# A change to a kernel

A Trainium2 kernel in Tile for eight cores. Each change is traced through the code before it is run; then its result is given, and at the end why.

## The inputs

From the reference program:

~~~python
kernel_name = 'mk_recurrent_d2_jaxref_r8_a2236b'
~~~

The reference program's inputs, by name, type and shape, before any split over the cores:

~~~text
L0_attn_x: bfloat16 [32, 256, 128]
L0_attn_A: bfloat16 [32, 32]
L0_attn_Bm: bfloat16 [32, 32]
L0_attn_C: bfloat16 [128, 32]
L0_attn_D: bfloat16 [128]
L0_attn_W_in: bfloat16 [32, 128]
L0_attn_b_in: bfloat16 [32]
L0_ffn_gate_w: bfloat16 [8, 128]
L0_ffn_gate_b: bfloat16 [8]
L0_ffn_w1: bfloat16 [8, 512, 128]
L0_ffn_b1: bfloat16 [8, 512]
L0_ffn_w2: bfloat16 [8, 128, 512]
L0_ffn_b2: bfloat16 [8, 128]
L1_attn_Wqkv_w: bfloat16 [3072, 128]
L1_attn_Wqkv_b: bfloat16 [3072]
L1_attn_Wo_w: bfloat16 [128, 1024]
L1_attn_Wo_b: bfloat16 [128]
L1_attn_ghost: bfloat16 [16]
L1_ffn_Wq: bfloat16 [128, 128]
L1_ffn_bq: bfloat16 [128]
L1_ffn_Wk: bfloat16 [128, 128]
L1_ffn_bk: bfloat16 [128]
L1_ffn_Wv: bfloat16 [128, 128]
L1_ffn_bv: bfloat16 [128]
L1_ffn_Wo: bfloat16 [128, 128]
L1_ffn_bo: bfloat16 [128]
L1_ffn_ln1_g: bfloat16 [128]
L1_ffn_ln1_b: bfloat16 [128]
L1_ffn_ln2_g: bfloat16 [128]
L1_ffn_ln2_b: bfloat16 [128]
L1_ffn_gate_w: bfloat16 [128, 8]
L1_ffn_gate_b: bfloat16 [8]
L1_ffn_W1: bfloat16 [8, 128, 512]
L1_ffn_b1: bfloat16 [8, 512]
L1_ffn_W2: bfloat16 [8, 512, 128]
L1_ffn_b2: bfloat16 [8, 128]
~~~

## The kernel

This version passes the check below. Parts that the changes do not touch are left out, as marked.

~~~python
import numpy as np
import ml_dtypes
import concourse.bass as bass
from concourse import mybir
BF = mybir.dt.bfloat16
F32 = mybir.dt.float32
U32 = mybir.dt.uint32
AF = mybir.ActivationFunctionType
OP = mybir.AluOpType
AX = mybir.AxisListType
BIG = 1.0e30
def input_shard_spec():
    return {"L0_attn_x": (("core_a", "core_b", "hbm"), None, None)}
def _consts():
    bf = ml_dtypes.bfloat16
    c = {}
    c["ident"] = np.eye(128, dtype=np.float32)
    i = np.arange(128)
    c["mqk"] = np.where(i[None, :] > i[:, None], -BIG, 0.0)
    e = np.zeros((128, 16, 128), np.float32)
    for h in range(16):
        r = (h // 8) * 8 + (h % 2) * 4 + (h // 2) % 4
        for o in (0, 16, 64, 80):
            e[o + r, h, :] = 1
    c["esel"] = e.reshape(128, -1)
    names = list(c)
    arr = np.concatenate([c[n] for n in names], axis=1).astype(bf)
    offs, at = {}, 0
    for n in names:
        offs[n] = (at, c[n].shape[1])
        at += c[n].shape[1]
    return arr, offs
def _merge(*streams):
    items = []
    for k, s in enumerate(streams):
        for i, f in enumerate(s):
            items.append(((i + 0.5) / len(s), k, i, f))
    for _, _, _, f in sorted(items, key=lambda t: t[:3]):
        f()
class _U:
    def __init__(self, fn, pe=0.0, act=0.0, dve=0.0, slots=1, deps=(), name=None, flex=0, lat=0.0):
        self.fn, self.pe, self.act, self.dve, self.slots = fn, pe, act, dve, slots
        self.deps, self.name, self.flex, self.lat = deps, name, flex, lat
def _plan(streams, nslots=6, sem=0.2, now=None):
    streams = [list(q) for q in streams if q]
    pos = [0] * len(streams)
    t = {"P": 0.0, "A": 0.0, "V": 0.0}
    ring, k = [0.0] * nslots, 0
    done = dict(now or {})
    names = {u.name for q in streams for u in q if u.name}
    left = [sum(u.pe + max(u.act, u.dve) + u.lat for u in q) for q in streams]
    while any(p < len(q) for p, q in zip(pos, streams)):
        best = None
        for i, q in enumerate(streams):
            if pos[i] == len(q):
                continue
            u = q[pos[i]]
            if any(d in names and d not in done for d in u.deps):
                continue
            st = max([t["P"]] + [done.get(d, 0.0) + sem for d in u.deps] + [ring[(k + n) % nslots] + sem for n in range(u.slots)])
            pe = st + u.pe
            act, dve, pick = u.act, u.dve, ""
            for _ in range(u.flex):
                if max(t["A"], pe) + act + 0.57 <= max(t["V"], pe) + dve + 0.66:
                    act, pick = act + 0.57, pick + "S"
                else:
                    dve, pick = dve + 0.66, pick + "V"
            a0 = max(t["A"], pe + sem) if act else pe
            v0 = max(t["V"], pe + sem) if dve else pe
            cost = (st - t["P"]) + 0.5 * max(a0 - pe, v0 - pe, 0.0) - 0.02 * left[i]
            if best is None or cost < best[0]:
                best = (cost, i, u, st, pe, act, dve, a0, v0, pick)
        _, i, u, st, pe, act, dve, a0, v0, pick = best
        t["P"] = pe
        if act:
            t["A"] = a0 + act
        if dve:
            t["V"] = v0 + dve
        end = max(pe, a0 + act if act else 0, v0 + dve if dve else 0)
        for n in range(u.slots):
            ring[(k + n) % nslots] = end
        k += u.slots
        if u.name:
            done[u.name] = end + u.lat
        left[i] -= u.pe + max(u.act, u.dve) + u.lat
        pos[i] += 1
        if u.flex:
            u.fn(pick)
        else:
            u.fn()
def kernel(tc, ins, outs):
    nc = tc.nc
    I = ins
    V, S, G, T, D = nc.vector, nc.scalar, nc.gpsimd, nc.tensor, nc.sync
    from contextlib import ExitStack
    es = ExitStack()
    with es:
        cp = es.enter_context(tc.tile_pool(name="cp", bufs=1))
        wk = es.enter_context(tc.tile_pool(name="wk", bufs=2))
        ps = es.enter_context(tc.tile_pool(name="ps", bufs=2, space=bass.MemoryType.PSUM))
        def pt(tag, bufs, shape, dt=F32):
            return ps.tile(list(shape), dt, name=tag, tag=tag, bufs=bufs)
        def sb(name, shape, dt=BF, tag=None):
            return cp.tile(list(shape), dt, name=name, tag=tag or name)
        flip = [0]
        def evac(out, in_, eng=None):
            if eng is None:
                eng = "SV"[flip[0] % 2]
                flip[0] += 1
            if eng == "S":
                S.copy(out, in_)
            else:
                V.tensor_copy(out, in_)
        x_sb = sb("x_sb", [128, 8, 128])
        D.dma_start(out=x_sb[:], in_=I["L0_attn_x"][:, :, :].rearrange("b (t p) d -> p (b t) d", p=128))
        arr, offs = _consts()
        cdram = nc.inline_tensor(arr, name="consts")
        cst = sb("cst", [128, arr.shape[1]])
        S.dma_start(out=cst[:, 0:128], in_=cdram[:, 0:128])
        def cc(n):
            a, w = offs[n]
            return cst[:, a:a + w]
        ident = cc("ident")
        gw_n = sb("gw_n", [8, 128])
        D.dma_start(out=gw_n[:], in_=I["L0_ffn_gate_w"][:, :])
        def bload(name, ap, n, eng=None):
            t = sb(name, [128, n])
            (eng or G).dma_start(out=t[:], in_=ap.partition_broadcast(128))
            return t
        w1n = sb("w1n", [128, 8, 4, 128], tag="w1n")
        w2n = sb("w2n", [128, 8, 512])
        def ldw(e0, e1):
            D.dma_start(out=w1n[:, e0:e1], in_=I["L0_ffn_w1"][e0:e1].rearrange("e (p c) d -> p e c d", c=4))
            S.dma_start(out=w2n[:, e0:e1], in_=I["L0_ffn_w2"][e0:e1].rearrange("e d h -> d e h"))
        ldw(0, 2)
        bmn = sb("bmn", [32, 32])
        D.dma_start(out=bmn[:], in_=I["L0_attn_Bm"][:, :])
        win = sb("win", [32, 128])
        D.dma_start(out=win[:], in_=I["L0_attn_W_in"][:, :])
        a0 = sb("a0", [32, 4, 32])
        D.dma_start(out=a0[:], in_=I["L0_attn_A"][:, :].unsqueeze(1).to_broadcast([32, 4, 32]))
        c4 = sb("c4", [128, 4, 32])
        D.dma_start(out=c4[:], in_=I["L0_attn_C"][:, :].unsqueeze(1).to_broadcast([128, 4, 32]))
        b1_0 = sb("b1_0", [128, 8, 4])
        S.dma_start(out=b1_0[:], in_=I["L0_ffn_b1"][:, :].rearrange("e (p c) -> p e c", c=4))
        b2_0 = sb("b2_0", [8, 128])
        S.dma_start(out=b2_0[:], in_=I["L0_ffn_b2"][:, :])
        gb0 = bload("gb0", I["L0_ffn_gate_b"][:], 8)
        iot = sb("iot", [128, 8], F32)
        iot_d = nc.inline_tensor(np.tile(np.arange(8, dtype=np.float32), (128, 1)), name="iot8")
        G.dma_start(out=iot[:], in_=iot_d[:, :])
        bin_ = sb("bin_", [32, 1])
        G.dma_start(out=bin_[:], in_=I["L0_attn_b_in"][:].rearrange("(p o) -> p o", o=1))
        ldw(2, 8)
        wqkvn = sb("wqkvn", [128, 24, 128], tag="wqkvn")
        D.dma_start(out=wqkvn[:], in_=I["L1_attn_Wqkv_w"][:, :].rearrange("(c p) d -> p c d", p=128))
        won = sb("won", [128, 1024], tag="t4")
        D.dma_start(out=won[:], in_=I["L1_attn_Wo_w"][:, :])
        wqk = sb("wqk", [128, 2, 128])
        D.dma_start(out=wqk[:, 0], in_=I["L1_ffn_Wq"][:, :])
        D.dma_start(out=wqk[:, 1], in_=I["L1_ffn_Wk"][:, :])
        wv2 = sb("wv2", [128, 128])
        wo2 = sb("wo2", [128, 128])
        D.dma_start(out=wv2[:], in_=I["L1_ffn_Wv"][:, :])
        D.dma_start(out=wo2[:], in_=I["L1_ffn_Wo"][:, :])
        D.dma_start(out=cst[:, 128:], in_=cdram[:, 128:])
# ... lines 167 to 176 left out
        G.dma_start(out=bqk_n[:], in_=I["L1_attn_Wqkv_b"][0:2048].rearrange("(c p) -> c p", p=128))
# ... lines 178 to 187 left out
        D.dma_start(out=bqp_n[:, :, 0:8], in_=I["L1_ffn_bq"][:].rearrange("(t g r) -> t g r", g=4, r=8))
        D.dma_start(out=bkp_n[:, :, 0:8], in_=I["L1_ffn_bk"][:].rearrange("(t g r) -> t g r", g=4, r=8))
        bv2 = sb("bv2", [128, 1])
        G.dma_start(out=bv2[:], in_=I["L1_ffn_bv"][:].rearrange("(p o) -> p o", o=1))
        bo2 = bload("bo2", I["L1_ffn_bo"][:], 128)
        ln1g = bload("ln1g", I["L1_ffn_ln1_g"][:], 128)
        ln1b = bload("ln1b", I["L1_ffn_ln1_b"][:], 128)
        ln2g = bload("ln2g", I["L1_ffn_ln2_g"][:], 128)
        ln2b = bload("ln2b", I["L1_ffn_ln2_b"][:], 128)
        gw1 = sb("gw1", [128, 8])
        G.dma_start(out=gw1[:], in_=I["L1_ffn_gate_w"][:, :])
        gb1 = bload("gb1", I["L1_ffn_gate_b"][:], 8)
        b1_1 = sb("b1_1", [128, 8, 4])
        D.dma_start(out=b1_1[:], in_=I["L1_ffn_b1"][:, :].rearrange("e (p c) -> p e c", c=4))
        b2_1 = sb("b2_1", [8, 128])
        D.dma_start(out=b2_1[:], in_=I["L1_ffn_b2"][:, :])
        I32 = mybir.dt.int32
        def rsqrt(var, n, name):
            ve = wk.tile([128, n], F32, name="ve_" + name)
            V.tensor_scalar(ve[:], var, 1e-5, None, OP.add)
            y = wk.tile([128, n], F32, name="y_" + name)
            a = wk.tile([128, n], F32, name="a_" + name)
            V.tensor_scalar(a[:].bitcast(I32), ve[:].bitcast(I32), 1, None, OP.logical_shift_right)
            V.tensor_scalar(y[:].bitcast(I32), a[:].bitcast(I32), -1.0, float(0x5F3759DF), OP.mult, OP.add)
            V.tensor_scalar(ve[:], ve[:], -0.5, None, OP.mult)
            for _ in range(3):
                V.tensor_tensor(a[:], y[:], y[:], OP.mult)
                V.tensor_tensor(a[:], a[:], ve[:], OP.mult)
                V.scalar_tensor_tensor(y[:], a[:], 1.5, y[:], OP.add, OP.mult)
            return y
        def stats(src, name, n):
            st = wk.tile([128, n, 6], F32, name="st_" + name)
            mv = wk.tile([128, n, 2], F32, name="mv_" + name)
            for t in range(n):
                V.bn_stats(st[:, t], src(t))
                V.bn_aggr(mv[:, t], st[:, t])
            return mv, rsqrt(mv[:, :, 1], n, name)
        def transposes(src, n, dst, p, eng=None):
            for t in range(n):
                T.transpose(p[:, t * 128:t * 128 + 128], src(t), ident)
            evac(dst, p[:, 0:n * 128], eng)
        def topk(lg, n, name):
            mx = wk.tile([128, n, 8], F32, name="mx" + name)
            ix = wk.tile([128, n, 8], U32, name="ix" + name)
            for t in range(n):
                V.max(mx[:, t], lg[:, t])
                V.max_index(ix[:, t], mx[:, t], lg[:, t])
            ixf = wk.tile([128, n, 2], F32, name="ixf" + name)
            V.tensor_copy(ixf[:], ix[:, :, 0:2])
            return mx, ixf
        def combT(cm, n, o, p, name):
            cb = wk.tile([128, n, 8], BF, name="cb" + name)
            V.tensor_copy(cb[:], cm)
            for t in range(n):
                T.transpose(p[0:8, t * 128:t * 128 + 128], cb[:, t], ident)
            V.tensor_copy(o, p[0:8, 0:n * 128])
        def bank(shape=(128, 512), dt=F32):
            return pt("B", 6, shape, dt)
        def bankh():
            return bank((128, 1024), BF)
        def med(shape=(128, 512), dt=F32):
            return pt("med", 1, shape, dt)
        def medh():
            return med((128, 1024), BF)
        def pom(shape=(128, 512), dt=F32):
            return pt("po", 1, shape, dt)
        w1T = sb("w1T", [128, 8, 4, 128])
        w2T = sb("w2T", [128, 8, 4, 128])
        def prep_l0(e):
            p = bankh()
            w2v = w2n[:, e].rearrange("d (p c) -> d c p", c=4)
            for c in range(4):
                T.transpose(p[:, c * 128:c * 128 + 128], w1n[:, e, c], ident)
            for c in range(4):
                T.transpose(p[:, 512 + c * 128:640 + c * 128], w2v[:, c], ident)
            V.tensor_copy(w1T[:, e].rearrange("p c h -> p (c h)"), p[:, 0:512])
            S.copy(w2T[:, e].rearrange("p c h -> p (c h)"), p[:, 512:1024])
        wqkvT = sb("wqkvT_", [128, 3072])
        woT = sb("woT", [128, 8, 128])
        def prep_l1(k):
            if k < 3:
                transposes(lambda c: wqkvn[:, k * 8 + c], 8, wqkvT[:, k * 1024:k * 1024 + 1024], bankh(), "S")
            else:
                transposes(lambda c: won[:, c * 128:c * 128 + 128], 8, woT[:].rearrange("p c h -> p (c h)"), bankh(), "S")
        mv0, rs0 = stats(lambda t: x_sb[:, t], "l0", 8)
        xn0 = sb("xn0", [128, 8, 128], tag="t1")
        for t in range(8):
            V.tensor_scalar(xn0[:, t], x_sb[:, t], mv0[:, t, 0:1], rs0[:, t:t + 1], OP.subtract, OP.mult)
        xnT = sb("xnT", [128, 1024], tag="t2")
        transposes(lambda t: xn0[:, t], 8, xnT[:], bankh(), "S")
        prep_l0(0)
        xT = sb("xT", [128, 1024], tag="t3")
        transposes(lambda t: x_sb[:, t], 8, xT[:], medh(), "S")
        gm = wk.tile([8, 1], F32, name="gm")
        V.reduce_sum(gm[:], gw_n[:], axis=AX.X)
        gc = wk.tile([8, 128], F32, name="gc", bufs=1)
        V.tensor_scalar(gm[:], gm[:], 1.0 / 128, None, OP.mult)
        V.tensor_scalar(gc[:], gw_n[:], gm[:, 0:1], None, OP.subtract)
        ghl = sb("ghl", [8, 2, 128])
        V.tensor_copy(ghl[:, 0], gc[:])
        V.tensor_tensor(ghl[:, 1], gc[:], ghl[:, 0], OP.subtract)
        gT = sb("gT", [128, 16])
        p = medh()
# ... lines 291 to 296 left out
        lg0 = wk.tile([128, 8, 16], F32, name="lg0s", bufs=1)
        V.tensor_copy(lg0[:], lgp)
        lg = wk.tile([128, 8, 8], F32, name="lg0")
        V.tensor_tensor(lg[:], lg0[:, :, 0:8], lg0[:, :, 8:16], OP.add)
        V.tensor_tensor(lg[:], lg[:], rs0[:].unsqueeze(2).to_broadcast([128, 8, 8]), OP.mult)
        V.tensor_tensor(lg[:], lg[:], gb0[:].unsqueeze(1).to_broadcast([128, 8, 8]), OP.add)
        def iotb(n):
            return iot[:].unsqueeze(1).to_broadcast([128, n, 8])
        _, ixf = topk(lg, 8, "0")
# ... lines 306 to 311 left out
        st = {}
# ... lines 313 to 360 left out
        def ssm_s(l):
            hb = st["hb"]
            p = med()
            sh = 4 ** l
            src, dst = hb[l % 2], hb[(l + 1) % 2]
            T.matmul(p[:, 0:256], lhsT=ident, rhs=src[:, 192:448], start=True, stop=False)
            for j in range(3):
                o = 192 - sh * (j + 1)
                T.matmul(p[:, 0:256], lhsT=st["lv"][l][j], rhs=src[:, o:o + 256], start=False, stop=(j == 2))
            V.tensor_copy(dst[:, 192:448], p[:, 0:256])
        accs0 = sb("accs0", [128, 8, 128], F32, tag="accs")
        b2s0 = sb("b2s0", [128, 8, 128], F32, tag="x2")
        cmi = sb("cmi", [128, 8, 8], I32)
        G.tensor_copy(cmi[:], cm0[:])
        def moe0_b2():
            for hf in range(2):
                p = bank()
                for t in range(4):
                    tt = hf * 4 + t
                    T.matmul(p[:, t * 128:t * 128 + 128], lhsT=cT0[:, tt * 128:tt * 128 + 128], rhs=b2_0[:], start=True, stop=True)
                evac(b2s0[:, hf * 4:hf * 4 + 4].rearrange("p a b -> p (a b)"), p[:], "S")
        def moe0(hf):
            us = []
            sl = slice(hf * 4, hf * 4 + 4)
            def hh(pick, e, k):
                if k == 0:
                    st["h0", hf, e] = wk.tile([128, 4, 512], BF, name="h0", tag="zA", bufs=3)
                hT = st["h0", hf, e]
                for j in range(2):
                    c = 2 * k + j
                    p = bank()
                    T.matmul(p[:], lhsT=w1T[:, e, c], rhs=xnT[:, hf * 512:hf * 512 + 512], start=True, stop=True)
                    if pick[j] == "V":
                        V.tensor_scalar(hT[:, c], p[:], b1f0[:, e, c:c + 1], 0.0, OP.add, OP.max)
                    else:
                        S.activation(hT[:, c], p[:], AF.Relu, bias=b1f0[:, e, c:c + 1])
            def yy(e):
                hT = st["h0", hf, e]
                p = bank()
                for t in range(4):
                    for c in range(4):
                        T.matmul(p[:, t * 128:t * 128 + 128], lhsT=hT[:, c, t * 128:t * 128 + 128], rhs=w2T[:, e, c], start=(c == 0), stop=(c == 3))
                V.copy_predicated(accs0[:, sl], cmi[:, sl, e:e + 1].to_broadcast([128, 4, 128]), p[:].rearrange("p (a b) -> p a b", a=4))
                if e == 7:
                    V.tensor_tensor(accs0[:, sl], accs0[:, sl], b2s0[:, sl], OP.add)
            for e in range(8):
                us.append(_U(lambda ch, e=e: hh(ch, e, 0), pe=0.53, flex=2, slots=2, deps=(f"prep{e}",)))
                if e:
                    us.append(_U(lambda e=e: yy(e - 1), pe=1.1, dve=0.6))
                us.append(_U(lambda ch, e=e: hh(ch, e, 1), pe=0.53, flex=2, slots=2))
            us.append(_U(lambda: yy(7), pe=1.1, dve=1.2, name=f"moe0{hf}"))
            return us
        ssm = [ssm_a] + [lambda l=l: ssm_p(l) for l in range(4)] + [lambda l=l: ssm_s(l) for l in range(4)]
        prep_l0(1)
        moe0_b2()
        preps = [_U(lambda e=e: prep_l0(e), pe=0.6, dve=0.33, act=0.48, name=f"prep{e}") for e in range(2, 8)]
        preps += [_U(lambda k=k: prep_l1(k), pe=0.6, act=0.9) for k in range(4)]
        costs = [(0.6, 1.5)] + [(0.6, 0.8)] * 4 + [(0.6, 0.33)] * 4
        su = [_U(f, pe=c[0], dve=c[1], deps=("" if n == 0 else f"ssm{n - 1}",), name=f"ssm{n}", lat=1.0, slots=0) for n, (f, c) in enumerate(zip(ssm, costs))]
        _plan([moe0(0), preps, su])
        b1f1 = sb("b1f1", [128, 8, 4], F32)
        G.tensor_copy(b1f1[:], b1_1[:])
        x1 = sb("x1", [128, 8, 128], F32)
        def silu_half(f, sv, xin, dst):
            th = wk.tile([128, 4, 128], F32, name="th", tag="th", bufs=1)
            S.activation(th[:], f, AF.Tanh, scale=0.5)
            V.scalar_tensor_tensor(th[:], th[:], 1.0, f, OP.add, OP.mult)
            V.tensor_tensor(th[:], sv, th[:], OP.mult)
            V.scalar_tensor_tensor(dst, th[:], 0.5, xin, OP.mult, OP.add)
        bqkT = sb("bqkT", [128, 16], F32)
        bpT = sb("bpT", [128, 8], F32)
        p = medh()
        T.transpose(p[:, 0:16], bqk_n[:], cc("ident")[0:16, 0:16])
        T.transpose(p[:, 16:20], bqp_n[:].rearrange("p a b -> p (a b)"), cc("ident")[0:4, 0:4])
        T.transpose(p[:, 20:24], bkp_n[:].rearrange("p a b -> p (a b)"), cc("ident")[0:4, 0:4])
        V.tensor_copy(bqkT[:], p[:, 0:16])
        V.tensor_copy(bpT[:], p[:, 16:24])
        p = med()
# ... lines 439 to 441 left out
        cb2 = sb("cb2", [128, 128], F32)
        V.tensor_tensor(cb2[:], p[:, 0:128], bo2[:], OP.add)
        xnf = sb("xnf", [128, 8, 128], F32, tag="wqkvn")
        xnb = sb("xnb", [128, 8, 128], tag="t4")
        x1T = sb("x1T", [128, 1024], tag="t3")
        def trans(hf):
            sl = slice(hf * 4, hf * 4 + 4)
            p = med()
            for t in range(4):
                tt = hf * 4 + t
                b, o = tt // 2, 192 + (tt % 2) * 128
                T.matmul(p[:, t * 128:t * 128 + 128], lhsT=ones1[:], rhs=dbc[0:1, :], start=True, stop=False)
                T.matmul(p[:, t * 128:t * 128 + 128], lhsT=st["hb"][0][:, o:o + 128], rhs=st["cT4"][:, b], start=False, stop=True)
            silu_half(accs0[:, sl], p[:].rearrange("p (a b) -> p a b", a=4), x_sb[:, sl], x1[:, sl])
            mv1, rs1 = stats(lambda t: x1[:, hf * 4 + t], "l1", 4)
            for t in range(4):
                tt = hf * 4 + t
                V.tensor_scalar(xnb[:, tt], x1[:, tt], mv1[:, t, 0:1], rs1[:, t:t + 1], OP.subtract, OP.mult)
            for t in range(4):
                tt = hf * 4 + t
                G.tensor_scalar(xnf[:, tt], x1[:, tt], mv1[:, t, 0:1], rs1[:, t:t + 1], OP.subtract, OP.mult)
            transposes(lambda t: xnb[:, hf * 4 + t], 4, x1T[:, hf * 512:hf * 512 + 512], medh(), "S")
            G.tensor_tensor(xnf[:, sl], xnf[:, sl], ln1b[:].unsqueeze(1).to_broadcast([128, 4, 128]), OP.add)
        trans(0)
        va2 = sb("va2", [128, 8, 16, 10])
        G.memset(va2[:, :, :, 8:9], 1.0)
        def evac_b(out, in_, bias, eng):
            if eng == "S":
                S.activation(out, in_, AF.Identity, bias=bias)
            else:
                V.tensor_scalar(out, in_, bias, None, OP.add)
        def qkp(hf):
            us = []
            if hf == 0:
                us.append(_U(lambda: st.update(qp=sb("qp", [128, 4, 1024], tag="w1T"), kp=sb("kp", [128, 4, 1024], tag="w2T")), slots=0, deps=("moe01",)))
            sl = slice(hf * 512, hf * 512 + 512)
            def qk(w, dst, bo, t2, pick):
                dst = st[dst]
                for i in range(2):
                    t4 = 2 * t2 + i
                    p = bank()
                    T.matmul(p[:], lhsT=w[:, 4 * t4:4 * t4 + 4].rearrange("p a b -> p (a b)"), rhs=x1T[:, sl], start=True, stop=True)
                    evac_b(dst[:, t4, sl], p[:], bpT[:, bo + t4:bo + t4 + 1], pick[i])
            def vv():
                p = bank()
                for t in range(4):
                    tt = hf * 4 + t
                    T.matmul(p[:, t * 128:t * 128 + 128], lhsT=x1T[:, tt * 128:tt * 128 + 128], rhs=wv2[:], start=True, stop=True)
                V.tensor_copy(va2[:, hf * 4:hf * 4 + 4].rearrange("p t h r -> p (t h) r")[:, :, 0:8], p[:].rearrange("p (x r) -> p x r", r=8))
            for t2 in range(2):
                us.append(_U(lambda ch, t2=t2: qk(wqp, "qp", 0, t2, ch), pe=0.53, flex=2, slots=2, deps=(f"x1T{hf}", "moe01")))
                us.append(_U(lambda ch, t2=t2: qk(wkp, "kp", 4, t2, ch), pe=0.53, flex=2, slots=2))
            us.append(_U(vv, pe=0.3, dve=0.6, name=f"qkp{hf}"))
            return us
        qT = sb("qT", [128, 8, 1024])
        kT = sb("kT", [128, 8, 1024])
        va = sb("va", [128, 8, 16, 66])
        G.memset(va[:, :, :, 64:65], 1.0)
        def qkv(hf):
            us = []
            sl = slice(hf * 512, hf * 512 + 512)
            def qk(j, pick):
                dst, c2 = (qT, kT)[j % 2], j // 2
                for i in range(2):
                    w = (j % 2) * 8 + c2 * 2 + i
                    p = bank()
                    T.matmul(p[:], lhsT=wqkvT[:, w * 128:w * 128 + 128], rhs=x1T[:, sl], start=True, stop=True)
                    evac_b(dst[:, c2 * 2 + i, sl], p[:], bqkT[:, w:w + 1], pick[i])
            def vv(t):
                tt = hf * 4 + t
                for i in range(2):
                    p = bank()
                    T.matmul(p[:], lhsT=x1T[:, tt * 128:tt * 128 + 128], rhs=wqkvT[:, 2048 + i * 512:2560 + i * 512], start=True, stop=True)
                    V.tensor_tensor(va[:, tt, 8 * i:8 * i + 8, 0:64], p[:].rearrange("p (h r) -> p h r", r=64), bv1[:, 512 * i:512 * i + 512].rearrange("p (h r) -> p h r", r=64), OP.add)
            for t in range(4):
                us.append(_U(lambda ch, t=t: qk(2 * t, ch), pe=0.53, flex=2, slots=2, deps=(f"x1T{hf}",)))
# ... lines 518 to 524 left out
        def att_max():
            for b in range(4):
                nm = wk.tile([128, 2, 16], F32, name="nm2")
# ... lines 528 to 535 left out
                nmb = wk.tile([128, 2, 16], BF, name="nm2b")
# ... lines 537 to 540 left out
                mt = wk.tile([16, 256], BF, name="mt2", bufs=1)
# ... lines 542 to 550 left out
        def att_t(b, t4):
            if t4 == 0:
                st["po"] = pom((128, 2, 16, 10))
            po = st["po"]
            z2 = wk.tile([128, 2, 2, 512], BF, name="z2", tag="zA", bufs=3)
            p = [bank((128, 2, 256)) for _ in range(4)]
            for kt in range(2):
                k0 = b * 256 + kt * 128
                for g in range(4):
                    T.matmul(p[g][:, kt], lhsT=ks(t4, g)[:, k0:k0 + 128], rhs=qs(t4, g)[:, b * 256:b * 256 + 256], start=True, stop=True)
            for g in range(4):
                exps.append(S.activation(z2[:, g // 2, g % 2], p[g][:].rearrange("p a b -> p (a b)"), AF.Exp, scale=float(r8)))
            for g in range(4):
                h = 4 * t4 + g
                for qt in range(2):
                    for kt in range(2):
                        o = kt * 256 + qt * 128
                        T.matmul(po[:, qt, h, 0:9], lhsT=z2[:, g // 2, g % 2, o:o + 128], rhs=va2[:, b * 2 + kt, h, 0:9], start=(kt == 0), stop=(kt == 1))
            if t4 < 3:
                return
            rr = wk.tile([128, 2, 16], F32, name="rr2")
            V.tensor_copy(chk[:, 0, b].rearrange("p (a h) -> p a h", a=2), po[:, :, :, 8])
            V.reciprocal(rr[:].rearrange("p a h -> p (a h)"), chk[:, 0, b])
            at = wk.tile([128, 2, 16, 8], BF, name="at2")
            V.tensor_tensor(at[:].rearrange("p a b r -> p (a b) r"), po[:].rearrange("p a b r -> p (a b) r")[:, :, 0:8], rr[:].rearrange("p a b -> p (a b)").unsqueeze(2).to_broadcast([128, 32, 8]), OP.mult)
            transposes(lambda qt: at[:, qt].rearrange("p h r -> p (h r)"), 2, attT[:, b * 256:b * 256 + 256], medh(), "V")
        def ln_res(src, g_, resb, dst, t0, name):
            mv, rs = stats(lambda t: src[:, t], name, 4)
            for t in range(4):
                V.scalar_tensor_tensor(src[:, t], src[:, t], mv[:, t, 0:1], g_[:], OP.subtract, OP.mult)
                V.scalar_tensor_tensor(dst[:, t0 + t], src[:, t], rs[:, t:t + 1], resb[:, t0 + t], OP.mult, OP.add)
        def ln1(hf):
            t0 = hf * 4
            if "x2" not in st:
                st["x2"] = sb("x2", [128, 8, 128], F32)
                st["x2T"] = sb("x2T", [128, 1024], tag="t2")
                st["cT1"] = sb("cT1", [8, 1024], tag="cT0")
            x2, x2T, cT1 = st["x2"], st["x2T"], st["cT1"]
            ao = wk.tile([128, 4, 128], F32, name="ao", tag="sv", bufs=1)
            p = med()
            for t in range(4):
                tt = t0 + t
                T.matmul(p[:, t * 128:t * 128 + 128], lhsT=attT[:, tt * 128:tt * 128 + 128], rhs=wo2[:], start=True, stop=True)
            V.tensor_tensor(ao[:], p[:].rearrange("p (a b) -> p a b", a=4), cb2[:].unsqueeze(1).to_broadcast([128, 4, 128]), OP.add)
            ln_res(ao, ln1g, xnf, x2, t0, "a")
            sl = slice(t0, t0 + 4)
            x2h = wk.tile([128, 4, 128], BF, name="x2h", bufs=1)
            x2l = wk.tile([128, 4, 128], BF, name="x2l", bufs=1)
            V.tensor_copy(x2h[:], x2[:, sl])
            V.tensor_tensor(x2l[:], x2[:, sl], x2h[:], OP.subtract)
            G.tensor_tensor(x2[:, sl], x2[:, sl], ln2b[:].unsqueeze(1).to_broadcast([128, 4, 128]), OP.add)
            x2lT = wk.tile([128, 512], BF, name="x2lT", bufs=1)
            transposes(lambda t: x2h[:, t], 4, x2T[:, t0 * 128:t0 * 128 + 512], medh(), "V")
            transposes(lambda t: x2l[:, t], 4, x2lT[:], medh(), "V")
            lgp = med((128, 4, 8))
            for t in range(4):
                T.matmul(lgp[:, t], lhsT=x2T[:, (t0 + t) * 128:(t0 + t) * 128 + 128], rhs=gw1[:], start=True, stop=False)
                T.matmul(lgp[:, t], lhsT=x2lT[:, t * 128:t * 128 + 128], rhs=gw1[:], start=False, stop=True)
            lg = wk.tile([128, 4, 8], F32, name="lg1")
            V.tensor_tensor(lg[:], lgp[:], gb1[:].unsqueeze(1).to_broadcast([128, 4, 8]), OP.add)
            mx, ixf = topk(lg, 4, "1")
            pe = wk.tile([128, 4, 8], F32, name="pe1")
            V.tensor_tensor(pe[:], mx[:], mx[:, :, 0:1].to_broadcast([128, 4, 8]), OP.subtract)
            exps.append(S.activation(pe[:], pe[:], AF.Exp))
            sm = wk.tile([128, 4], F32, name="sm1")
            V.reduce_sum(sm[:], pe[:], axis=AX.X)
            V.reciprocal(sm[:], sm[:])
            c2 = wk.tile([128, 4, 8], F32, name="c21")
            V.tensor_tensor(pe[:], pe[:], sm[:].unsqueeze(2).to_broadcast([128, 4, 8]), OP.mult)
            cm = cm1[:, sl]
            V.tensor_tensor(cm, iotb(4), ixf[:, :, 0:1].to_broadcast([128, 4, 8]), OP.is_equal)
            V.tensor_tensor(cm, cm, pe[:, :, 0:1].to_broadcast([128, 4, 8]), OP.mult)
            V.tensor_tensor(c2[:], iotb(4), ixf[:, :, 1:2].to_broadcast([128, 4, 8]), OP.is_equal)
            V.tensor_tensor(c2[:], c2[:], pe[:, :, 1:2].to_broadcast([128, 4, 8]), OP.mult)
            V.tensor_tensor(cm, cm, c2[:], OP.add)
            combT(cm, 4, cT1[:, t0 * 128:t0 * 128 + 512], medh(), "1")
        sv1 = sb("sv1", [128, 8, 128], F32)
        hq = lambda c, par: qT[64 * par:64 * par + 64, c]
        hk = lambda c, par: kT[64 * par:64 * par + 64, c]
        ztile = {}
        def g_max(b, g):
            B0 = b * 256
            nm = wk.tile([128, 2, 2, 2, 4], F32, name="nm1", bufs=1)
            for half in range(2):
                for qt in range(2):
                    for m in range(qt + 1):
# ... lines 637 to 641 left out
                        for i in range(ni):
                            for par in range(2):
                                c = half * 4 + m * ni + i
                                T.matmul(p[par][:, i], lhsT=hq(c, par)[:, B0 + qt * 128:B0 + qt * 128 + 128], rhs=hk(c, par)[:, B0:B0 + kw], start=False, stop=(i == ni - 1), skip_group_check=True)
                        for par in range(2):
                            V.tensor_reduce(nm[:, qt, half, par, m * ni:m * ni + ni], p[par][:], AX.X, OP.max, negate=True)
            nhl = wk.tile([128, 2, 2, 64], BF, name="nhl", bufs=1)
            V.memset(nhl[:], 0.0)
# ... lines 650 to 652 left out
            for dup in range(2):
                V.tensor_tensor(nhl[:, :, dup, 16:32], nmv, nhl[:, :, 0, 0:16], OP.subtract)
            g["mt"] = wk.tile([128, 256], BF, name="mt1", bufs=1)
            transposes(lambda qt: nhl[:, qt].rearrange("p a b -> p (a b)"), 2, g["mt"][:], bankh(), "V")
        def g_exp(b, g, slow=False):
            B0 = b * 256
            us = []
            def one(half, kt, m):
                qw = 256 - 128 * kt
                ni = 2 * (kt + 1)
                key = (half, kt)
                if key not in g:
                    if kt == 0:
                        g[key] = wk.tile([128, 2, 4, 256], BF, name="z0", tag="z0", bufs=4)
                    else:
                        g[key] = wk.tile([128, 2, 4, 128], BF, name="z1", tag="z1", bufs=3)
                z = g[key]
                p = [bank((128, ni, qw)) for _ in range(2)]
                for i in range(ni):
                    c = half * 4 + m * ni + i
                    for par in range(2):
                        T.matmul(p[par][:, i], lhsT=hk(c, par)[:, B0 + kt * 128:B0 + kt * 128 + 128], rhs=hq(c, par)[:, B0 + 128 * kt:B0 + 256], start=True, stop=not slow)
                    for par in range(2):
                        if slow:
                            T.matmul(p[par][:, i], lhsT=cc("esel")[64 * par:64 * par + 64, (2 * c + par) * 128:(2 * c + par) * 128 + 128], rhs=g["mt"][64 * par:64 * par + 64, 128 * kt:256], start=False, stop=True)
                for par in range(2):
                    exps.append(S.activation(z[:, par, m * ni:m * ni + ni], p[par][:], AF.Exp, scale=0.125))
                if (m + 1) * ni == 4:
                    zz = z[:].rearrange("p a i q -> p (a i) q")[:, :, 0:128]
                    G.affine_select(zz, zz, pattern=[[0, 8], [1, 128]], compare_op=OP.is_ge, fill=0.0, base=0, channel_multiplier=-1)
                    if kt == 1 and not slow:
                        g["zm", half] = zm = wk.tile([128, 2, 4, 128], BF, name="zm", tag="zm", bufs=2)
                        V.tensor_tensor(zm[:], g[half, 0][:, :, :, 128:256], z[:], OP.max)
            for half in range(2):
                for kt in range(2):
                    for m in range(2 - kt):
                        us.append(lambda half=half, kt=kt, m=m: one(half, kt, m))
            return us
        def g_zmax(b, g, slow=False):
            us = []
            def one(qt):
                if "gm" not in g:
                    g["gm"] = wk.tile([128, 2, 16], F32, name="gm1", bufs=2)
                perm = lambda v: v.rearrange("p (f i r) -> p f r i", f=2, r=2)
                if slow:
                    V.tensor_copy(g["gm"][:, qt], ghost[:])
                    return
                for half in range(2):
                    p = bank((128, 8, 128), BF)
                    for k in range(8):
                        src = g[half, 0][:, k // 4, k % 4, 0:128] if qt == 0 else g["zm", half][:, k // 4, k % 4]
                        T.transpose(p[:, k], src, ident)
                    V.tensor_reduce(chk[:, 1, b, qt * 16 + half * 8:qt * 16 + half * 8 + 8], p[:], AX.X, OP.max)
                em = chk[:, 1, b, qt * 16:qt * 16 + 16].rearrange("p (f r i) -> p f r i", f=2, r=2)
                V.tensor_tensor(perm(g["gm"][:, qt]), em, perm(ghost[:]), OP.mult)
            for qt in range(2):
                us.append(lambda qt=qt: one(qt))
            return us
        def g_av(b, g):
            us = []
            def one(qt, part):
                if part == 0:
                    g["ob"] = wk.tile([128, 16, 64], BF, name="ob", bufs=1)
# ... lines 716 to 718 left out
                for h in range(h0, h1):
                    half, par, i = h // 8, h % 2, (h // 2) % 4
                    o = p[:, h - h0]
                    z0, z1 = g[(half, 0)], g[(half, 1)]
                    if qt == 0:
                        T.matmul(o, lhsT=z0[:, par, i, 0:128], rhs=va[:, 2 * b, h, 0:65], start=True, stop=True)
                    else:
                        T.matmul(o, lhsT=z0[:, par, i, 128:256], rhs=va[:, 2 * b, h, 0:65], start=True, stop=False)
                        T.matmul(o, lhsT=z1[:, par, i], rhs=va[:, 2 * b + 1, h, 0:65], start=False, stop=True)
                rc = wk.tile([128, 6], F32, name="rc")
                n = h1 - h0
                V.tensor_tensor(rc[:, 0:n], p[:, :, 64], g["gm"][:, qt, h0:h1], OP.add)
                V.reciprocal(rc[:, 0:n], rc[:, 0:n])
                V.tensor_tensor(ob[:, h0:h1], p[:, :, 0:64], rc[:, 0:n].unsqueeze(2).to_broadcast([128, n, 64]), OP.mult)
                if part < 2:
                    return
                oT = wk.tile([128, 8, 128], BF, name="oT", bufs=1)
                transposes(lambda c: ob[:, 2 * c:2 * c + 2].rearrange("p a b -> p (a b)"), 8, oT[:].rearrange("p a b -> p (a b)"), medh(), "V")
                p = med()
                for c in range(8):
                    T.matmul(p[:, 0:128], lhsT=oT[:, c], rhs=woT[:, c], start=(c == 0), stop=(c == 7))
                V.tensor_tensor(sv1[:, 2 * b + qt], p[:, 0:128], bo1[:], OP.add)
            for qt in range(2):
                for part in range(3):
                    us.append(lambda qt=qt, part=part: one(qt, part))
            return us
        w1v = lambda e, c: st["w1b"][:].rearrange("d e (p c) -> d e c p", c=4)[:, e, c]
        f1 = {}
        def moe1(hf):
            us = []
            t0 = hf * 4
            def beg():
                if not f1:
                    f1a = sb("f1a", [128, 8, 128], F32, tag="accs")
                    f1.update({0: f1a[:, 0:4], 1: f1a[:, 4:8]})
                p = bank()
                for t in range(4):
                    tt = t0 + t
                    T.matmul(p[:, t * 128:t * 128 + 128], lhsT=st["cT1"][:, tt * 128:tt * 128 + 128], rhs=b2_1[:], start=True, stop=True)
                V.tensor_copy(f1[hf].rearrange("p a b -> p (a b)"), p[:])
            def hh(e, k):
                if k == 0:
                    st["h1", hf, e] = wk.tile([128, 4, 512], BF, name="h1", tag="zA", bufs=3)
                hT = st["h1", hf, e]
                for j in range(2):
                    c = 2 * k + j
                    p = bank()
                    T.matmul(p[:], lhsT=w1v(e, c), rhs=st["x2T"][:, t0 * 128:t0 * 128 + 512], start=True, stop=True)
                    gl.append(S.activation(hT[:, c], p[:], AF.Gelu, bias=b1f1[:, e, c:c + 1]))
            def yy(e):
                hT = st["h1", hf, e]
                p = bank()
                for t in range(4):
                    for c in range(4):
                        T.matmul(p[:, t * 128:t * 128 + 128], lhsT=hT[:, c, t * 128:t * 128 + 128], rhs=st["w2b"][:, e, c], start=(c == 0), stop=(c == 3))
                for t in range(4):
                    V.scalar_tensor_tensor(f1[hf][:, t], p[:, t * 128:t * 128 + 128], cm1[:, t0 + t, e:e + 1], f1[hf][:, t], OP.mult, OP.add)
            us.append(beg)
            for e in range(8):
                us.append(lambda e=e: hh(e, 0))
                us.append(lambda e=e: hh(e, 1))
                if e:
                    us.append(lambda e=e: yy(e - 1))
            us.append(lambda: yy(7))
            return us
        gl = []
        evs = []
        def fin1(hf):
            sl = slice(hf * 4, hf * 4 + 4)
            ff = wk.tile([128, 4, 128], F32, name="ff", tag="sv", bufs=1)
            mv, rs = stats(lambda t: f1[hf][:, t], "b", 4)
            for t in range(4):
                V.scalar_tensor_tensor(f1[hf][:, t], f1[hf][:, t], mv[:, t, 0:1], ln2g[:], OP.subtract, OP.mult)
                V.scalar_tensor_tensor(ff[:, t], f1[hf][:, t], rs[:, t:t + 1], st["x2"][:, hf * 4 + t], OP.mult, OP.add)
            if "xo" not in st:
                st["xo"] = sb("xo", [128, 8, 128], tag="t4")
            xo = st["xo"]
            silu_half(ff[:], sv1[:, sl], x1[:, sl], xo[:, sl])
            every = nc.dram_tensor(f"every{hf}", [8, 128, 512], BF)
            with tc.collective(replica_groups=[list(range(8))], shared_outs=[every[:, :, :]], sems=1) as cl:
                (recv,) = cl.sems
                cl.remote_dma_broadcast_einops(every[:, :, :], xo[:, sl].rearrange("p t d -> p (t d)"), remote_sem=recv, repeat="R p f -> S R p f")
                cl.wait_inc(recv, 16, acquire=[every[:, :, :]])
            of = outs[0][:, :, :].rearrange("(r b) (t p) d -> r p (b t) d", r=8, p=128)
            for r in range(8):
                D.dma_start(out=of[r][:, sl], in_=every[r].rearrange("p (t d) -> p t d", d=128))
        LIM = 1.0e25
        gst = [dict() for _ in range(4)]
        def load_w1():
            st["w1b"] = w1b = sb("w1b", [128, 8, 512], tag="w1n")
            st["w2b"] = w2b = sb("w2b", [128, 8, 4, 128], tag="w2n")
            D.dma_start(out=w1b[:], in_=I["L1_ffn_W1"][:].rearrange("e d f -> d e f"))
            D.dma_start(out=w2b[:], in_=I["L1_ffn_W2"][:].rearrange("e (p c) d -> p e c d", c=4))
        load_w1()
        sA, sB, sC = [], [], []
        for hf in range(2):
            sA += qkp(hf)
            sB += qkv(hf)
            for b in (2 * hf, 2 * hf + 1):
                for t in range(4):
                    sA.append(_U(lambda b=b, t=t: att_t(b, t), pe=0.9, act=1.9, dve=1.2 if t == 3 else 0, slots=4, deps=(f"qkp{hf}",), name=f"att{b}{t}"))
                for n, f in enumerate(g_exp(b, gst[b])):
                    sB.append(_U(f, pe=0.45, act=0.95, dve=0.6 if n % 3 == 2 else 0, slots=2, deps=(f"qkv{hf}",), name=f"exp{b}{n}", lat=1.3))
                for n, f in enumerate(g_zmax(b, gst[b])):
                    sC.append(_U(f, pe=1.1, dve=2.4, slots=2, deps=(f"exp{b}5",), name=f"zm{b}{n}"))
                if b < 3:
                    for n, f in enumerate(g_av(b, gst[b])):
                        sC.append(_U(f, pe=0.4 + (n % 3 == 2) * 1.7, dve=0.6 + (n % 3 == 2) * 0.8, deps=(f"zm{b}1",)))
            sA.append(_U(lambda hf=hf: ln1(hf), pe=1.0, dve=6.0, slots=0, deps=(f"att{2 * hf + 1}3",), name=f"ln{hf}", lat=4.0))
        t1 = [_U(lambda: trans(1), pe=0.6, dve=5.0, slots=0, deps=("moe01",), name="x1T1", lat=3.0)]
        _plan([moe0(1), t1, sA, sB, sC], now={"x1T0": 9.0})
        mm = wk.tile([128, 2], F32, name="mm", bufs=1)
        V.reduce_max(mm[:, 0:1], chk[:].rearrange("p a b c -> p (a b c)"), axis=AX.X)
        V.tensor_reduce(mm[:, 1:2], chk[:].rearrange("p a b c -> p (a b c)"), AX.X, OP.min)
        mmb = wk.tile([128, 2], BF, name="mmb", bufs=1)
        V.tensor_copy(mmb[:], mm[:])
        p = bankh()
        for k in range(2):
            T.transpose(p[0:1, k * 128:k * 128 + 128], mmb[:, k:k + 1], ident)
        m1 = wk.tile([1, 2], F32, name="m1", bufs=1)
        V.tensor_reduce(m1[:, 0:1], p[0:1, 0:128], AX.X, OP.max)
        V.tensor_reduce(m1[:, 1:2], p[0:1, 128:256], AX.X, OP.min)
        V.tensor_scalar(m1[:, 0:1], m1[:, 0:1], LIM, None, OP.is_lt)
        flag = wk.tile([1, 1], mybir.dt.int32, name="flag", bufs=1)
        V.tensor_scalar(m1[:, 1:2], m1[:, 1:2], 1.0 / LIM, m1[:, 0:1], OP.is_gt, OP.mult)
        V.tensor_scalar(flag[:], m1[:, 1:2], 0.0, None, OP.is_equal)
        _merge(moe1(0), g_av(3, gst[3]))
        rv = nc.values_load(flag[0:1, 0:1], min_val=0, max_val=1)
        with tc.If(rv != 0):
            att_max()
            for b in range(4):
# ... lines 850 to 855 left out
                g_max(b, g)
                for u in g_exp(b, g, True) + g_zmax(b, g, True) + g_av(b, g):
                    u()
            for u in moe1(0):
                u()
        sN = moe1(1)
        for u in sN[:4]:
            u()
        fin1(0)
        for u in sN[4:]:
            u()
        fin1(1)
~~~

## The check

Each version is built for the chip and then run in the instruction-level simulator with its race detector on. The run must end, and the outputs must be finite and agree with the reference within bounds. A version can fail by a data race, a semaphore race, a deadlock, NaN or inf, wrong values, a read of memory that it has not written, or a refusal by the build. The simulator fills memory that was never written with NaN and refuses most reads of bytes that still belong to an earlier tile. Tile gives a tile its slot at its first write; tiles of one tag take their slots in the order in which the code first writes them, while other ready work may be reordered; a deadlock over slots is found when the kernel is built.

## Change 1, to the kernel above

~~~diff
--- before.py
+++ after.py
@@ -41,10 +41,10 @@
     def __init__(self, fn, pe=0.0, act=0.0, dve=0.0, slots=1, deps=(), name=None, flex=0, lat=0.0):
         self.fn, self.pe, self.act, self.dve, self.slots = fn, pe, act, dve, slots
         self.deps, self.name, self.flex, self.lat = deps, name, flex, lat
-def _plan(streams, nslots=6, sem=0.2, now=None):
+def _plan(streams, nslots=6, sem=0.2, now=None, dve0=0.0):
     streams = [list(q) for q in streams if q]
     pos = [0] * len(streams)
-    t = {"P": 0.0, "A": 0.0, "V": 0.0}
+    t = {"P": 0.0, "A": 0.0, "V": dve0}
     ring, k = [0.0] * nslots, 0
     done = dict(now or {})
     names = {u.name for q in streams for u in q if u.name}
@@ -112,7 +112,8 @@
             else:
                 V.tensor_copy(out, in_)
         x_sb = sb("x_sb", [128, 8, 128])
-        D.dma_start(out=x_sb[:], in_=I["L0_attn_x"][:, :, :].rearrange("b (t p) d -> p (b t) d", p=128))
+        for hf in range(2):
+            (D, S)[hf].dma_start(out=x_sb[:, 4 * hf:4 * hf + 4], in_=I["L0_attn_x"][2 * hf:2 * hf + 2, :, :].rearrange("b (t p) d -> p (b t) d", p=128))
         arr, offs = _consts()
         cdram = nc.inline_tensor(arr, name="consts")
         cst = sb("cst", [128, arr.shape[1]])
@@ -210,7 +211,7 @@
             V.tensor_scalar(a[:].bitcast(I32), ve[:].bitcast(I32), 1, None, OP.logical_shift_right)
             V.tensor_scalar(y[:].bitcast(I32), a[:].bitcast(I32), -1.0, float(0x5F3759DF), OP.mult, OP.add)
             V.tensor_scalar(ve[:], ve[:], -0.5, None, OP.mult)
-            for _ in range(3):
+            for _ in range(2):
                 V.tensor_tensor(a[:], y[:], y[:], OP.mult)
                 V.tensor_tensor(a[:], a[:], ve[:], OP.mult)
                 V.scalar_tensor_tensor(y[:], a[:], 1.5, y[:], OP.add, OP.mult)
@@ -269,13 +270,17 @@
                 transposes(lambda c: wqkvn[:, k * 8 + c], 8, wqkvT[:, k * 1024:k * 1024 + 1024], bankh(), "S")
             else:
                 transposes(lambda c: won[:, c * 128:c * 128 + 128], 8, woT[:].rearrange("p c h -> p (c h)"), bankh(), "S")
-        mv0, rs0 = stats(lambda t: x_sb[:, t], "l0", 8)
+        rs0 = wk.tile([128, 8], F32, name="rs0", bufs=1)
         xn0 = sb("xn0", [128, 8, 128], tag="t1")
-        for t in range(8):
-            V.tensor_scalar(xn0[:, t], x_sb[:, t], mv0[:, t, 0:1], rs0[:, t:t + 1], OP.subtract, OP.mult)
         xnT = sb("xnT", [128, 1024], tag="t2")
-        transposes(lambda t: xn0[:, t], 8, xnT[:], bankh(), "S")
-        prep_l0(0)
+        for hf in range(2):
+            mv0, rsh = stats(lambda t: x_sb[:, 4 * hf + t], "l0", 4)
+            for t in range(4):
+                V.tensor_scalar(xn0[:, 4 * hf + t], x_sb[:, 4 * hf + t], mv0[:, t, 0:1], rsh[:, t:t + 1], OP.subtract, OP.mult)
+            G.tensor_copy(rs0[:, 4 * hf:4 * hf + 4], rsh[:])
+            transposes(lambda t: xn0[:, 4 * hf + t], 4, xnT[:, 512 * hf:512 * hf + 512], bankh(), "S")
+            if hf == 0:
+                prep_l0(0)
         xT = sb("xT", [128, 1024], tag="t3")
         transposes(lambda t: x_sb[:, t], 8, xT[:], medh(), "S")
         gm = wk.tile([8, 1], F32, name="gm")
@@ -421,8 +426,8 @@
         b1f1 = sb("b1f1", [128, 8, 4], F32)
         G.tensor_copy(b1f1[:], b1_1[:])
         x1 = sb("x1", [128, 8, 128], F32)
-        def silu_half(f, sv, xin, dst):
-            th = wk.tile([128, 4, 128], F32, name="th", tag="th", bufs=1)
+        def silu_gate(f, sv, xin, dst, n):
+            th = wk.tile([128, n, 128], F32, name=f"th{n}", bufs=1 if n == 4 else 2)
             S.activation(th[:], f, AF.Tanh, scale=0.5)
             V.scalar_tensor_tensor(th[:], th[:], 1.0, f, OP.add, OP.mult)
             V.tensor_tensor(th[:], sv, th[:], OP.mult)
@@ -452,7 +457,7 @@
                 b, o = tt // 2, 192 + (tt % 2) * 128
                 T.matmul(p[:, t * 128:t * 128 + 128], lhsT=ones1[:], rhs=dbc[0:1, :], start=True, stop=False)
                 T.matmul(p[:, t * 128:t * 128 + 128], lhsT=st["hb"][0][:, o:o + 128], rhs=st["cT4"][:, b], start=False, stop=True)
-            silu_half(accs0[:, sl], p[:].rearrange("p (a b) -> p a b", a=4), x_sb[:, sl], x1[:, sl])
+            silu_gate(accs0[:, sl], p[:].rearrange("p (a b) -> p a b", a=4), x_sb[:, sl], x1[:, sl], 4)
             mv1, rs1 = stats(lambda t: x1[:, hf * 4 + t], "l1", 4)
             for t in range(4):
                 tt = hf * 4 + t
@@ -682,7 +687,7 @@
                     G.affine_select(zz, zz, pattern=[[0, 8], [1, 128]], compare_op=OP.is_ge, fill=0.0, base=0, channel_multiplier=-1)
                     if kt == 1 and not slow:
                         g["zm", half] = zm = wk.tile([128, 2, 4, 128], BF, name="zm", tag="zm", bufs=2)
-                        V.tensor_tensor(zm[:], g[half, 0][:, :, :, 128:256], z[:], OP.max)
+                        G.tensor_tensor(zm[:], g[half, 0][:, :, :, 128:256], z[:], OP.max)
             for half in range(2):
                 for kt in range(2):
                     for m in range(2 - kt):
@@ -783,25 +788,26 @@
             return us
         gl = []
         evs = []
-        def fin1(hf):
-            sl = slice(hf * 4, hf * 4 + 4)
-            ff = wk.tile([128, 4, 128], F32, name="ff", tag="sv", bufs=1)
-            mv, rs = stats(lambda t: f1[hf][:, t], "b", 4)
-            for t in range(4):
-                V.scalar_tensor_tensor(f1[hf][:, t], f1[hf][:, t], mv[:, t, 0:1], ln2g[:], OP.subtract, OP.mult)
-                V.scalar_tensor_tensor(ff[:, t], f1[hf][:, t], rs[:, t:t + 1], st["x2"][:, hf * 4 + t], OP.mult, OP.add)
+        def fin1(q):
+            hf, k = q // 2, q % 2
+            sl = slice(q * 2, q * 2 + 2)
+            f = f1[hf][:, 2 * k:2 * k + 2]
+            ff = wk.tile([128, 2, 128], F32, name="ff", bufs=2)
+            mv, rs = stats(lambda t: f[:, t], "b", 2)
+            for t in range(2):
+                V.scalar_tensor_tensor(f[:, t], f[:, t], mv[:, t, 0:1], ln2g[:], OP.subtract, OP.mult)
+                V.scalar_tensor_tensor(ff[:, t], f[:, t], rs[:, t:t + 1], st["x2"][:, q * 2 + t], OP.mult, OP.add)
             if "xo" not in st:
                 st["xo"] = sb("xo", [128, 8, 128], tag="t4")
             xo = st["xo"]
-            silu_half(ff[:], sv1[:, sl], x1[:, sl], xo[:, sl])
-            every = nc.dram_tensor(f"every{hf}", [8, 128, 512], BF)
-            with tc.collective(replica_groups=[list(range(8))], shared_outs=[every[:, :, :]], sems=1) as cl:
+            silu_gate(ff[:], sv1[:, sl], x1[:, sl], xo[:, sl], 2)
+            every = nc.dram_tensor(f"every{q}", [8, 2, 128, 128], BF)
+            with tc.collective(replica_groups=[list(range(8))], shared_outs=[every[:, :, :, :]], sems=1) as cl:
                 (recv,) = cl.sems
-                cl.remote_dma_broadcast_einops(every[:, :, :], xo[:, sl].rearrange("p t d -> p (t d)"), remote_sem=recv, repeat="R p f -> S R p f")
-                cl.wait_inc(recv, 16, acquire=[every[:, :, :]])
-            of = outs[0][:, :, :].rearrange("(r b) (t p) d -> r p (b t) d", r=8, p=128)
-            for r in range(8):
-                D.dma_start(out=of[r][:, sl], in_=every[r].rearrange("p (t d) -> p t d", d=128))
+                cl.remote_dma_broadcast_einops(every[:, :, :, :], xo[:, sl], remote_sem=recv, repeat="R p t d -> S R t p d")
+                cl.wait_inc(recv, 16, acquire=[every[:, :, :, :]])
+            of = outs[0][:, :, :].rearrange("(r b) s d -> b r (s d)", r=8)
+            D.dma_start(out=of[q], in_=every[:, :, :, :].rearrange("r t p d -> r (t p d)"))
         LIM = 1.0e25
         gst = [dict() for _ in range(4)]
         def load_w1():
@@ -818,7 +824,7 @@
                 for t in range(4):
                     sA.append(_U(lambda b=b, t=t: att_t(b, t), pe=0.9, act=1.9, dve=1.2 if t == 3 else 0, slots=4, deps=(f"qkp{hf}",), name=f"att{b}{t}"))
                 for n, f in enumerate(g_exp(b, gst[b])):
-                    sB.append(_U(f, pe=0.45, act=0.95, dve=0.6 if n % 3 == 2 else 0, slots=2, deps=(f"qkv{hf}",), name=f"exp{b}{n}", lat=1.3))
+                    sB.append(_U(f, pe=0.5, act=0.95, slots=2, deps=(f"qkv{hf}",), name=f"exp{b}{n}", lat=3.5))
                 for n, f in enumerate(g_zmax(b, gst[b])):
                     sC.append(_U(f, pe=1.1, dve=2.4, slots=2, deps=(f"exp{b}5",), name=f"zm{b}{n}"))
                 if b < 3:
@@ -826,7 +832,7 @@
                         sC.append(_U(f, pe=0.4 + (n % 3 == 2) * 1.7, dve=0.6 + (n % 3 == 2) * 0.8, deps=(f"zm{b}1",)))
             sA.append(_U(lambda hf=hf: ln1(hf), pe=1.0, dve=6.0, slots=0, deps=(f"att{2 * hf + 1}3",), name=f"ln{hf}", lat=4.0))
         t1 = [_U(lambda: trans(1), pe=0.6, dve=5.0, slots=0, deps=("moe01",), name="x1T1", lat=3.0)]
-        _plan([moe0(1), t1, sA, sB, sC], now={"x1T0": 9.0})
+        _plan([moe0(1), t1, sA, sB, sC], now={"x1T0": 10.0}, dve0=6.0)
         mm = wk.tile([128, 2], F32, name="mm", bufs=1)
         V.reduce_max(mm[:, 0:1], chk[:].rearrange("p a b c -> p (a b c)"), axis=AX.X)
         V.tensor_reduce(mm[:, 1:2], chk[:].rearrange("p a b c -> p (a b c)"), AX.X, OP.min)
@@ -862,6 +868,10 @@
         for u in sN[:4]:
             u()
         fin1(0)
-        for u in sN[4:]:
+        for u in sN[4:8]:
             u()
         fin1(1)
+        for u in sN[8:]:
+            u()
+        fin1(2)
+        fin1(3)
~~~

### Trace

1. The diff, in order.
 - `_plan`: new argument `dve0` seeds the model's V clock. It touches no memory.
 - `x_sb` load: two DMAs, on D and S, each covering four of eight columns.
 - `rsqrt`: two Newton rounds instead of three.
 - Layer-0 norm: per-half stats, a new `rs0` tile [128,8] F32 filled by G, two half transposes through tag B, and `prep_l0(0)` between them.
 - `silu_gate`: tiles `th4` (1 buffer) and `th2` (2 buffers) replace tag `th`.
 - `zm`: the max moves from V to G.
 - `fin1(q)`: quarters, `ff` with two buffers, four DRAM tensors `every0..3`, four collectives, one output DMA each.
 - Plan costs: `lat=3.5`, no dve on exp units, `now` 10.0, `dve0=6.0`.
 - Tail: `fin1(1)` after `sN[4:8]`, and `fin1(2)` and `fin1(3)` last.

2. Input load. hf=0 writes `x_sb[:, 0:4]` from batches 0:2, and hf=1 writes `x_sb[:, 4:8]` from 2:4. With 256 rows per batch, `(b t)` gives 2*2 = 4 columns, equal to the slice. Together they cover 0..7 once. Each reader of the tile gets its waits from Tile, whichever queue carries the load. Closed.

3. `rsqrt` with two rounds. Can precision break the result? The magic-constant guess is off by at most about 3.4e-2. One round gives about 1.8e-3, and two about 5e-6 relative. bf16 rounding after it is about 4e-3. The layer-0 gate multiplies by `rs0` before adding `gb0`, so a routing flip needs two logits within roughly 1e-5 of each other. With 1024 tokens on a core that is improbable, though not excluded. The formula itself is intact: `ve` is already scaled by -0.5, and each round writes `a`, then `y`.

4. Layer-0 halves. hf=0: `stats(..., "l0", 4)` reads columns 0..3, and `xn0[:, 0..3]` uses `mv0[:, t, 0:1]` and `rsh[:, t:t+1]` with t = 0..3. hf=1 reads columns 4..7 with the same local indices. Each `y_l0` tile is read by V and by `G.tensor_copy(rs0[:, 4*hf:4*hf+4], rsh[:])`; wk has two buffers and there are two calls, so neither is replaced early.
 The later read `rs0[:].unsqueeze(2)` needs all eight columns: 0..3 and 4..7 are both written by G in SBUF, where GpSimd may work. Lines 291 to 296 and 306 to 311 are left out, and whether they read `mv0` cannot be seen; the printed gate removes the mean through `gc`, so nothing printed needs it.
 The transposes write p[:, 0:512] of a bf16 bank tile and evacuate 512 columns to `xnT[:, 512*hf:512*hf+512]`. Four times 128 is 512, so no unwritten column is read. `prep_l0(0)` needs `w1n` and `w2n` expert 0, loaded by `ldw(0, 2)`.

5. `silu_gate`. `trans` passes n=4 with [128,4,128] operands; `fin1` passes n=2 with [128,2,128]. The printed calls all use the new name. Space: `th4` replaces the 2 KiB of `th`; `th2` adds 2*1 KiB and `ff` adds 2*1 KiB, while `ao` keeps tag `sv` at 2 KiB. The growth is about 4 KiB per partition, less what the smaller stats tiles release. Tiles in omitted lines prevent a total, so this remains a small open risk.

6. `zm` on G. Are the operands legal? `g[half, 0][:, :, :, 128:256]` and `z[:]` are bf16 SBUF tiles of shape [128,2,4,128]; no PSUM operand is present, which matters because the Trainium skill (GPSIMD Engine Reference) gives this engine no PSUM access. Its elementwise work keeps each core on its own 16 partitions.
 Does the max read z before the mask lands? `G.affine_select` writes `z` and, earlier, columns 0:128 of z0; the max reads z0 columns 128:256, written by the exp. Core k masks and reads its own partitions, and Tile additionally tracks the same-engine and the ScalarE dependencies. For half 0, kt=1: m=0, ni=4, so `(m+1)*ni == 4` holds and all of z is filled by then. For kt=0: ni=2, and the select follows m=1.

7. Slots under the new plan. `lat=3.5` moves zmax later in the model and raises `left` for sB, so exps may go further ahead. Can this close a cycle? Tag zm has two slots: batch 1 half 0 waits for `zmax(0)` qt=1. That wait blocks a G operation, not a bank; the zmax work reads only already computed z0/zm tiles and can proceed.
 Tag z1 has three slots: the fourth is batch 1 half 1, released by `g_av(0)`. A stuck exp there holds two of six B banks. The z0 fifth slot is batch 2 half 0; two more such units before `g_av(0)` would fill six banks. But batch 2's exps follow the `qkv1` units, which need `x1T1`, which needs `moe01`, and by the model that lies well beyond `exp05` plus 3.5. Zmax and av units of batch 0 become eligible around the middle of batch 1's exps, and sC is bid against sB by start time. The greedy order was not run out in full, and `g_av` is partly omitted, so deadlock is the main residual risk.

8. `fin1` indices. q=0: hf=0, k=0, f is tiles 0:2, and sl is 0:2. q=1: tiles 2:4 of f1[0]. q=3: hf=1, k=1, f1[1] tiles 2:4, sl 6:8. `x2` index q*2+t reaches 7. f1[0] is complete after `moe1(0)`, including the If, so `fin1(1)` after `sN[4:8]` is sound. `fin1(2)` and `fin1(3)` follow all of `sN`, whose last unit is yy(7).

9. Collective and output. `xo[:, sl]` is [p 128, t 2, d 128]; `every{q}` is [8,2,128,128], matching `S R t p d` with 8 ranks. Each collective owns its tensor and its `recv`, and waits 16 as before with acquire on the whole tensor.
 Output: `(r b) s d -> b r (s d)` with r=8 gives of[q] as [8, 32768]; the source `r (t p d)` is 2*128*128 = 32768. Row s = t*128+p matches the load order, and q is batch q since each batch has two tiles. Rows are 65536 bytes, and 8 rows keep descriptor counts far below 65,535. Both sides keep the dtype the earlier D copies had. How the einops helper lowers the t/p exchange is unseen; the printed pattern names every dim once with p leading on the SBUF side.

10. `xo` takes tag t4 after `xnb`, whose last readers are transposes inside `trans(1)`, long before. Later `xo` slices are disjoint from those being sent.

11. Weighing. No printed line shows a certain fault. The riskiest new access is the p/t exchanged broadcast into `every{q}` read back as `r (t p d)`; the shape and the `acquire=[every[:, :, :, :]]` wait close it. Behind it stand a slot deadlock from the reordered plan, and the 4 KiB of extra space. The forecast is that the version passes.

Verdict before the run: it passes the check (chance of passing: 69 in 100).

### Result

The version was refused by the build.

~~~text
AssertionError: tensor_tensor on nc.gpsimd: max with in0 dt.bfloat16, in1 dt.bfloat16 and out dt.bfloat16 has no Pool-engine datapath: with a floating-point out the Pool engine runs only pow, or add, subtract and mult on floating-point inputs (neuron-cc: NCC_IBIR766 "the Pool engine only supports pow/add/subtract/mult for float TensorTensor", or NCC_IXCG966 / NCC_IXCG083 when in0 is a 32- or 64-bit integer); use nc.vector.tensor_tensor
~~~

## Trying a fix

The message refuses a `tensor_tensor` on `nc.gpsimd` whose operation is max and whose `in0`, `in1` and `out` are all bfloat16. For a `tensor_tensor` with a floating-point output, as the message puts it, the Pool engine runs only pow, or add, subtract and mult on floating-point inputs. The change rewrote one line in `g_exp` as `G.tensor_tensor(zm[:], g[half, 0][:, :, :, 128:256], z[:], OP.max)`; `zm`, the z0 tile and `z` are each allocated as BF, so all three types match. Step 6 checked memory and ordering, but not the operation. The other printed `G.tensor_tensor` calls use `OP.add`, so none repeats the slip. One repair is to supply an elementwise max on an engine that has one. Add or mult on Pool would give other values to the row maxima taken in `g_zmax`. VectorE ran this same max in the passing version, so only that line returns to `V`.

~~~diff
--- before.py
+++ after.py
@@ -688,5 +688,5 @@
                     if kt == 1 and not slow:
                         g["zm", half] = zm = wk.tile([128, 2, 4, 128], BF, name="zm", tag="zm", bufs=2)
-                        G.tensor_tensor(zm[:], g[half, 0][:, :, :, 128:256], z[:], OP.max)
+                        V.tensor_tensor(zm[:], g[half, 0][:, :, :, 128:256], z[:], OP.max)
             for half in range(2):
                 for kt in range(2):
~~~

The refused instruction is gone, and the two bf16 SBUF inputs keep their shapes, with Tile ordering the max after `G.affine_select`. No tile or byte is added. The plan still charges the exp units no dve, which shapes the emission order and the S or V pick of the flex units. The refusal stopped the build early, so a slot deadlock under `lat=3.5`, the added space of `th2` and `ff`, or the permuted broadcast into `every{q}` may still show. None has a printed fault, so a pass is likelier. Chance of passing: 75 in 100.

The patched version was refused by the build.

~~~text
ValueError: Not enough space for pool "wk" with 62.84375 kb per partition, max_allocated=0 in MemoryType.SB. There was 61.71875 kb per partition left
Pool allocated at kernel.py:99
~~~

### A second try, on top of the first

The run shows the first cause was right: the Pool max is gone, and a fault it hid now shows. Pool `wk` asks for 62.84375 kb per partition and 61.71875 kb is left, so 1.125 kb is missing. Before the change, `ff` shared tag `sv` with `ao` and every `silu_half` tile used tag `th`, one 2 KiB slot each. The change gives `ff` its own tag with two slots of 2 * 128 * 4 = 1 KiB, and adds two 1 KiB slots for `th2` beside `th4`. That is 4 KiB more, while slot `sv` stays reserved for `ao`. Step 5 named this growth as a risk. A repair has to free at least 1.125 kb; dropping one buffer of `ff` or `th2` frees only 1. Putting `ff` back under `sv` frees 2 and keeps both `th2` slots.

~~~diff
--- before.py
+++ after.py
@@ -793,5 +793,5 @@
             sl = slice(q * 2, q * 2 + 2)
             f = f1[hf][:, 2 * k:2 * k + 2]
-            ff = wk.tile([128, 2, 128], F32, name="ff", bufs=2)
+            ff = wk.tile([128, 2, 128], F32, name="ff", tag="sv", bufs=1)
             mv, rs = stats(lambda t: f[:, t], "b", 2)
             for t in range(2):
~~~

The pool falls to 60.84375 kb, 0.875 kb below what is left, and `ff` at 1 KiB fits the 2 KiB slot. Each quarter's `ff` waits for the last read of the one before, which rests on nothing later, as `ao` ends in `ln1(1)`; no slot cycle arises there. Still untested are the slot order under the new plan costs, the permuted broadcast into `every{q}` and two rounds in `rsqrt`. A pass remains likelier than not. Chance of passing: 77 in 100.

The patched version passed the check.

The passing run confirms both repairs: the max on VectorE ends the refusal, and `ff` under tag `sv` brings pool `wk` within its space. The patched version was not run on a chip. The patch cures both faults for the check. It gives up the max on GpSimd and the second `ff` buffer, so one quarter's `ff` waits for the last reads of the one before. The exp units in the plan still carry no `dve` for the max and could be mended.

## Why change 1 failed

The rule comes from the first message: what decides is the operator together with the dtypes, on the engine that is named, and neither memory nor schedule enters. Before the change the max ran on VectorE, outside that rule. The second rule is that a pool reserves every tag's slots, each at its largest tile, and the total must fit beside the pools already placed. The shared tags `sv` and `th` kept it within that.

On a chip. The build refuses this version, so no program exists and nothing reaches a chip.

The trace in hindsight. Step 6 went wrong. It asked whether the operands of the moved max are legal and answered with their memory and shape: bf16 SBUF tiles, "no PSUM operand is present". It never asked whether GpSimd has `OP.max` for a floating-point `tensor_tensor`. The diff showed the change of engine and the operator, and the tile allocations showed `BF`.

Step 5 counted the main growth rightly, 2048 - 2048 + 2048 + 2048 = 4096 bytes before the 32 bytes of `rs0` and the smaller stats tiles, but called it "a small open risk". The second refusal showed that it did not fit. The printed lines give no total, so the trace could not have settled this, but it could have weighed it more heavily.

Step 11 ranked the `every{q}` broadcast as the riskiest access and put the space last. Its sentence "No printed line shows a certain fault" was false, since the `zm` line is refused whatever the schedule, and so was its forecast of a pass. The slot deadlock of step 7 was left open; the patched version keeps the plan's costs, with the max back on VectorE, and the check passed it.

To carry over. When a change moves an elementwise instruction from VectorE to GpSimd, check the operator together with the input and output dtypes against what the Pool engine runs, besides memory and shape. A floating-point `tensor_tensor` max is refused there. When a change splits a shared tag into tags of its own, count the slots that are added against the space that is left, and treat an unknown total as a real risk.
